# A change to a kernel

A Trainium2 kernel in Tile. Each change is traced through the code before it is run; then its result is given, and at the end why.

## The inputs

From the reference program:

~~~python
kernel_name = 'mk_xattn_ffn_d1_seqx_r4_08d96b'
~~~

The reference program's inputs, by name, type and shape:

~~~text
x: float32 [16, 256, 256]
ctx_1024: float32 [16, 256, 256]
L0_xattn_w_q: float32 [256, 256]
L0_xattn_w_k: float32 [256, 256]
L0_xattn_w_v: float32 [256, 256]
L0_xattn_w_o: float32 [256, 256]
L0_ffn_q_node_w: float32 [15, 256]
L0_ffn_q_node_b: float32 [15]
L0_ffn_q_w1: float32 [16, 256, 64]
L0_ffn_q_b1: float32 [16, 64]
L0_ffn_q_w2: float32 [16, 64, 256]
L0_ffn_q_b2: float32 [16, 256]
L0_ffn_k_node_w: float32 [15, 256]
L0_ffn_k_node_b: float32 [15]
L0_ffn_k_w1: float32 [16, 256, 64]
L0_ffn_k_b1: float32 [16, 64]
L0_ffn_k_w2: float32 [16, 64, 256]
L0_ffn_k_b2: float32 [16, 256]
L0_ffn_v_node_w: float32 [15, 256]
L0_ffn_v_node_b: float32 [15]
L0_ffn_v_w1: float32 [16, 256, 64]
L0_ffn_v_b1: float32 [16, 64]
L0_ffn_v_w2: float32 [16, 64, 256]
L0_ffn_v_b2: float32 [16, 256]
~~~

## The kernel

This version passes the check below. Parts that the changes do not touch are left out, as marked.

~~~python
from contextlib import ExitStack
import concourse.bass as bass
import concourse.tile as tile
from concourse import mybir
from concourse.masks import make_identity
from concourse._compat import with_exitstack
FP = mybir.dt.float32
BF = mybir.dt.bfloat16
I32 = mybir.dt.int32
AF = mybir.ActivationFunctionType
ALU = mybir.AluOpType
AX = mybir.AxisListType
P = 128
NB, S, D = 16, 256, 256
T = NB * S
NH, DH = 16, 16
HR = 32
G = P // HR
HCH = NH // G
NF, NL, NN, HW = 3, 16, 15, 64
PB = 2
TP = PB * S
NP = NB // PB
NT = TP // P
DC = D // P
HC = NL * HW // P
NJ = T // P + NL - 1
EPS = 1e-5
MASKED = -1e30
@with_exitstack
def xattn_ffn(ctx: ExitStack, tc: tile.TileContext, x, ctxT, wq, wk, wv, wo,
              node_w, node_b, w1, b1, w2, b2, out):
    nc = tc.nc
    PS = bass.MemoryType.PSUM
    ET = mybir.EngineType
    const = ctx.enter_context(tc.tile_pool(name="const", bufs=1))
    xs = [nc.dram_tensor(f"xs_{f}", (NL * (P + T), D), FP, kind="Internal").ap() for f in range(NF)]
    ys = [nc.dram_tensor(f"ys_{f}", (NJ * P, D), FP, kind="Internal").ap() for f in range(NF)]
    xres = const.tile([P, T // P, D], FP, tag="xres", name="xres")
    ident = const.tile([P, P], FP, tag="ident", name="ident")
    make_identity(nc, ident)
    later = const.tile([P, S], FP, tag="later", name="later")
# ... lines 43 to 45 left out
    own, first = [], []
    for e in range(2):
        for dst, n, row in ((own, DH, DH * e), (first, 1, DH * (1 - e))):
            t = const.tile([P, 1], FP, tag=f"rows{e}{n}", name=f"rows{e}{n}")
            with tc.tile_pool(name="setup", bufs=1) as pool:
                w = pool.tile([P, G, n], FP, tag=f"w{e}{n}", name=f"w{e}{n}")
# ... lines 52 to 57 left out
    for e in range(2):
        t = const.tile([P, 1], FP, tag=f"scaled{e}", name=f"scaled{e}")
        nc.vector.tensor_scalar(t, own[e], DH ** -0.5, None, ALU.mult)
        scaled.append(t)
    above = const.tile([P, P], BF, tag="above", name="above")
# ... lines 63 to 65 left out
    every = const.tile([P, P], BF, tag="every", name="every")
    nc.gpsimd.memset(every, 1.0)
    region = const.tile([P, NF, NL], FP, tag="region", name="region")
    nc.gpsimd.iota(region, pattern=[[0, NF], [P + T, NL]], base=P, channel_multiplier=0,
                   allow_small_or_imprecise_dtypes=True)
    number = const.tile([P, 1], FP, tag="number", name="number")
    nc.gpsimd.iota(number, pattern=[[0, 1]], base=0, channel_multiplier=1,
                   allow_small_or_imprecise_dtypes=True)
    leaves = const.tile([P, T // P, NF, NL], BF, tag="leaves", name="leaves")
    dest = const.tile([P, T // P, NF], FP, tag="dest", name="dest")
    dest_i = const.tile([P, T // P, NF], I32, tag="dest_i", name="dest_i")
    ones = const.tile([P, NT * NF, 1], FP, tag="ones", name="ones")
    nc.gpsimd.memset(ones, 1.0)
    parts = const.tile([P, 2 * NT], FP, tag="parts", name="parts")
    nc.gpsimd.memset(parts, -1.0 / D)
    eps = const.tile([P, 2 * NT], FP, tag="eps", name="eps")
    nc.gpsimd.memset(eps, EPS)
    tot = const.tile([P, NF * NL], FP, tag="tot", name="tot")
    follows = const.tile([P, NF, NL], FP, tag="follows", name="follows")
    nc.gpsimd.memset(follows, 1.0)
    nc.gpsimd.memset(follows[:, :, 0:1], 0.0)
    nb_sb = const.tile([P, 1], FP, tag="nb", name="nb_sb")
    nc.gpsimd.memset(nb_sb, 0.0)
    for e in range(2):
        nc.gpsimd.dma_start(out=nb_sb[HW * e:HW * e + NF * NN, :], in_=node_b.rearrange("o n -> n o"))
    leafw = ctx.enter_context(tc.tile_pool(name="leafw", bufs=2))
    AFTER = {"reuse_waits": "tile"}
    b1_sb = const.tile([HW, NF, NL // 2, 2], FP, tag="b1", name="b1_sb")
    for e in range(2):
        nc.gpsimd.dma_start(out=b1_sb[:, :, :, e],
                            in_=b1[e * HW:(e + 1) * HW, :].rearrange("h (f c) -> h f c", f=NF))
    w1_sb, w2_sb = {}, {}
    def leaf_weights(f, pool, engine):
        w1_sb[f] = pool.tile([P, DC, NL * HW], FP, tag="w1", name=f"w1_{f}")
        engine.dma_start(out=w1_sb[f], in_=w1[f].rearrange("(c p) n -> p c n", p=P))
        w2_sb[f] = pool.tile([HW + 1, NL, D], FP, tag="w2", name=f"w2_{f}")
        engine.dma_start(out=w2_sb[f][0:HW], in_=w2[f].rearrange("(l h) n -> h l n", h=HW))
        engine.dma_start(out=w2_sb[f][HW:HW + 1], in_=b2[f:f + 1])
    nc.scalar.preload_act_table_set("natural_log_exp_and_others")
    late = ctx.enter_context(tc.tile_pool(name="late", bufs=2))
    def first_stage(stack):
        one = stack.enter_context(tc.tile_pool(name="one", bufs=1))
        two = stack.enter_context(tc.tile_pool(name="two", bufs=2))
        three = stack.enter_context(tc.tile_pool(name="three", bufs=3))
        six = stack.enter_context(tc.tile_pool(name="six", bufs=6))
        ps = stack.enter_context(tc.tile_pool(name="ps_c", bufs=1, space=PS))
        banks = [[ps.tile([P, TP], FP, tag=f"b{i}{g}", name=f"bank{i}{g}") for g in range(G)] for i in range(2)]
        xts, cts = {}, {}
        def load_x(p):
            xts[p] = xres[:, p * NT:(p + 1) * NT, :]
            nc.sync.dma_start(out=xts[p], in_=x[p * TP:(p + 1) * TP, :].rearrange("(t p) d -> p t d", p=P))
        def load_ctx(p):
            cts[p] = two.tile([P, DC, TP], FP, tag="ctx", name=f"ctx_{p}")
            nc.sync.dma_start(out=cts[p], in_=ctxT[:, p * TP:(p + 1) * TP].rearrange("(c p) t -> p c t", p=P))
        load_x(0)
        load_ctx(0)
        def weight(name, src):
            t = one.tile([P, DC, src.shape[1]], FP, tag=name, name=name)
            nc.sync.dma_start(out=t, in_=src.rearrange("(c p) n -> p c n", p=P))
            return t
        wk_sb, wq_sb, wv_sb, wo_sb = (weight(n, w) for n, w in (("wk", wk), ("wq", wq), ("wv", wv), ("wo", wo)))
        nw_sb = one.tile([P, DC, HW], FP, tag="nw", name="nw")
# ... lines 128 to 130 left out
        for i in range(2):
            va = one.tile([P, NT, NH, HR], FP, tag=f"va{i}", name=f"va{i}")
# ... lines 133 to 135 left out
            mx = one.tile([P, 2, G, HR], FP, tag=f"mx{i}", name=f"mx{i}")
            nc.gpsimd.memset(mx, 0.0)
            mxs.append(mx)
        spots, used = [banks[0] + banks[1]], [0]
        def bank():
            used[0] += 1
            return spots[0][(used[0] - 1) % len(spots[0])]
        qTs, kTs, aTs, xns, xnTs, gos, ways, sofar = {}, {}, {}, {}, {}, {}, {}, {}
        sums = one.tile([P, 2 * NT], FP, tag="sums", name="sums")
        negm = one.tile([P, 2 * NT], FP, tag="negm", name="negm")
        squares = one.tile([P, 2 * NT], FP, tag="squares", name="squares")
        def add_up(p, tiles):
            for t in tiles:
                junk = two.tile([P, D], BF, tag="junka", name=f"junks_{p}_{t}")
                nc.scalar.activation(junk, xts[p][:, t, :], AF.Identity, accum_out=sums[:, t:t + 1])
        def means(a, b):
            nc.vector.tensor_tensor(negm[:, a:b], sums[:, a:b], parts[:, a:b], ALU.mult)
        def spread(k, p, tiles):
            for t in tiles:
                junk = two.tile([P, D], BF, tag="junka", name=f"junkq_{k}_{p}_{t}")
                nc.scalar.activation(junk, xts[p][:, t, :], AF.Square, bias=negm[:, 4 * k + t:4 * k + t + 1],
                                     accum_out=squares[:, 4 * k + t:4 * k + t + 1])
        scales, logs = {}, {}
        def roots(a, b, name):
            n = b - a
            ve = three.tile([P, 2 * NT], FP, tag="ve", name=f"ve{name}")[:, 0:n]
            nc.vector.scalar_tensor_tensor(ve, squares[:, a:b], 1.0 / D, eps[:, a:b], ALU.mult, ALU.add)
            ln = three.tile([P, 2 * NT], FP, tag="ln", name=f"ln{name}")[:, 0:n]
            nc.scalar.activation(ln, ve, AF.Ln)
            y = three.tile([P, 2 * NT], FP, tag="y0", name=f"y0{name}")[:, 0:n]
            nc.scalar.activation(y, ln, AF.Exp, scale=-0.5)
            logs[0] = ve, y
        def rstd(a, b, name):
            ve, y = logs[0]
            t = three.tile([P, 2 * NT], FP, tag="yt", name=f"yt{name}")[:, 0:b - a]
            nc.vector.tensor_tensor(t, ve, y, ALU.mult)
            nc.vector.scalar_tensor_tensor(t, t, -0.5, y, ALU.mult, ALU.mult)
            rs = two.tile([P, 2 * NT], FP, tag="rs", name=f"rs{name}")
            nc.vector.scalar_tensor_tensor(rs[:, a:b], t, 1.5, y, ALU.add, ALU.mult)
            nm = two.tile([P, 2 * NT], FP, tag="nm", name=f"nm{name}")
            nc.vector.tensor_tensor(nm[:, a:b], negm[:, a:b], rs[:, a:b], ALU.mult)
            scales[0] = rs, nm
        def normalise(k, p, tiles):
            kind = "ab"[k]
            if tiles[0] == 0:
                pool = late if k else one
                xns[kind, p] = pool.tile([P, NT, D], FP, tag="xn" + kind, name=f"xn{kind}{p}")
            rs, nm = scales[0]
            for t in tiles:
                i = 4 * k + t
                nc.gpsimd.tensor_scalar(xns[kind, p][:, t, :], xts[p][:, t, :], rs[:, i:i + 1], nm[:, i:i + 1],
                                        ALU.mult, ALU.add)
        def turn(kind, p, h):
            if h == 0:
                xnTs[kind, p] = one.tile([P, DC, TP], FP, tag="xnT" + kind, name=f"xnT{kind}_{p}")
            pt = bank().rearrange("p (c t) -> p c t", c=DC)
            for c in range(DC):
                for t in range(2):
                    nc.tensor.transpose(pt[:, c, t * P:(t + 1) * P], xns[kind, p][:, 2 * h + t, c * P:(c + 1) * P], ident)
            nc.scalar.copy(xnTs[kind, p][:, :, h * S:(h + 1) * S], pt)
        def project(p, m, w, src, dst, scale, bias):
            pk = bank()
            for d in range(DC):
                nc.tensor.matmul(pk, w[:, d, m * P:(m + 1) * P], src[:, d, :], start=(d == 0), stop=(d == DC - 1))
            for e in range(2):
                nc.scalar.activation(dst[:, 2 * m + e, :], pk, AF.Identity, scale=scale[e], bias=bias[e])
        def queries(p, m):
            if m == 0:
                qTs[p] = two.tile([P, HCH, TP], FP, tag="xqT", name=f"xqT_{p}")
            project(p, m, wq_sb, xnTs["a", p], qTs[p], scaled, (0.0, 0.0))
        def keys(p, m):
            if m == 0:
                kTs[p] = two.tile([P, HCH, TP], FP, tag="xkT", name=f"xkT_{p}")
                aTs[p] = two.tile([P, DC, TP], FP, tag="aT", name=f"aT_{p}")
            project(p, m, wk_sb, cts[p], kTs[p], own, first)
        def values(p, h):
            pv = bank()
            for t in range(2):
                for d in range(DC):
                    at = (2 * h + t) * P
                    nc.tensor.matmul(pv[:, t * D:(t + 1) * D], cts[p][:, d, at:at + P], wv_sb[:, d, :],
                                     start=(d == 0), stop=(d == DC - 1))
            nc.scalar.copy(vas[p % 2][:, 2 * h:2 * h + 2, :, 0:DH], pv.rearrange("p (t h d) -> p t h d", t=2, d=DH))
        def residual(p, h):
            po = bank()
            for t in range(2):
                for d in range(DC):
                    at = (2 * h + t) * P
                    nc.tensor.matmul(po[:, t * D:(t + 1) * D], aTs[p][:, d, at:at + P], wo_sb[:, d, :],
                                     start=(d == 0), stop=(d == DC - 1))
            for t in range(2):
                xt = xts[p][:, 2 * h + t, :]
                nc.vector.tensor_tensor_reduce(xt, po[:, t * D:(t + 1) * D], xt, 1.0, 0.0, ALU.add, ALU.add,
                                               sums[:, NT + 2 * h + t:NT + 2 * h + t + 1])
        turned_nodes, backs = {}, {}
        def nodes(p, a=0, n=NT):
            w = n // 2 * P
            pn = bank()[:, 0:w]
            for d in range(DC):
                for e in range(2):
                    at = a * P + e * w
                    nc.tensor.matmul(pn[HW * e:HW * e + HW], nw_sb[:, d, :], xnTs["b", p][:, d, at:at + w],
                                     start=(d == 0), stop=(d == DC - 1), skip_group_check=True)
            tn = one.tile([P, D], FP, tag="tn", name=f"tn_{p}_{a}")
            nc.scalar.activation(tn[:, 0:w], pn, AF.Identity, bias=nb_sb)
            turned_nodes[p, a] = tn
        def back(p, a=0, n=NT):
            tn = turned_nodes.pop((p, a))
            pt = bank()[:, 0:n * HW].rearrange("p (j r) -> p j r", r=P)
            for j in range(n // 2):
                nc.tensor.transpose(pt[:, j, :], tn[:, j * P:(j + 1) * P], ident)
            gos[p, a] = two.tile([P, NT, NF * NN], FP, tag="go", name=f"go_{p}_{a}")[:, 0:n]
            for e in range(2):
                nc.vector.tensor_scalar(gos[p, a][:, e * n // 2:(e + 1) * n // 2], pt[:, :, HW * e:HW * e + NF * NN], 0.0, None, ALU.is_ge)
        def route(p, levels, a=0, n=NT):
            t0 = p * NT + a
            go = gos[p, a].rearrange("p t (f n) -> p (t f) n", f=NF)
            for k in levels:
                if k == 8:
                    nxt = leaves[:, t0:t0 + n].rearrange("p t f (k e) -> p (t f) k e", e=2)
                else:
                    nxt = two.tile([P, NT * NF, k, 2], FP, tag=f"w{2 * k}", name=f"way{2 * k}_{p}_{a}")[:, 0:n * NF]
                way = ways.pop((p, a)) if k > 1 else ones[:, 0:n * NF]
                nc.vector.tensor_tensor(nxt[:, :, :, 1], way, go[:, :, k - 1:2 * k - 1], ALU.mult)
                nc.vector.tensor_tensor(nxt[:, :, :, 0], way, nxt[:, :, :, 1], ALU.subtract)
                ways[p, a] = nxt.rearrange("p t n e -> p t (n e)")
        def add_leaves(p, a=0, n=NT):
            t0 = p * NT + a
            for t in range(t0, t0 + n + (t0 + n == T // P - 2)):
                sofar[t] = six.tile([P, NF * NL], BF, tag="sofar", name=f"sofar_{t}")
                if t == 0:
                    nc.gpsimd.memset(sofar[t], 0.0)
                else:
                    nc.gpsimd.tensor_tensor(sofar[t], sofar[t - 1],
                                            leaves[:, t - 1].rearrange("p f l -> p (f l)"), ALU.add)
        rows = []
        ranks = {}
        def tile_leaves(t):
            return leaves[:, t].rearrange("p f l -> p (f l)")
        def totals():
            t = T // P - 2
            bank_of_totals = bank()
            for i, b in enumerate((sofar[t], tile_leaves(t), tile_leaves(t + 1))):
                nc.tensor.matmul(bank_of_totals[:, 0:NF * NL], every, b, start=(i == 0), stop=(i == 2))
            nc.vector.tensor_copy(tot, bank_of_totals[:, 0:NF * NL])
        def counts(p, a=0, n=NT):
# ... lines 282 to 289 left out
            rk = two.tile([P, NT, NF * NL], FP, tag="rk", name=f"rk_{t0}")[:, 0:n]
# ... lines 291 to 295 left out
        def places(p, a=0, n=NT):
            t0 = p * NT + a
            nc.vector.tensor_reduce(dest[:, t0:t0 + n].rearrange("p t f -> p (t f)"), ranks.pop((p, a)), AX.X, ALU.add)
            nc.vector.tensor_tensor(dest_i[:, t0:t0 + n], dest[:, t0:t0 + n], dest[:, t0:t0 + n], ALU.max)
            rows.extend((f, t0 + t, xns["b", p][:, a + t, :]) for f in range(NF) for t in range(n))
            rows.sort(key=lambda r: r[0] if r[1] >= (NP - 2) * NT else -1)
        scatters, ending = {f: [] for f in range(NF)}, [False]
        zero = one.tile([P, D], FP, tag="tn", name="zero")
        nc.gpsimd.memset(zero, 0.0)
        def zeros():
            for f in range(NF):
                z = nc.gpsimd.dma_start(out=xs[f].rearrange("(l r) d -> r l d", l=NL)[0:P],
                                        in_=zero.unsqueeze(1).to_broadcast([P, NL, D]))
                tc.add_to_no_dep_group(f"xs_{f}", z.ins)
                scatters[f].append(z)
        def send(n):
            if ending[0]:
                n = min(n, sum(f == 0 or t < (NP - 2) * NT for f, t, _ in rows))
            for f, t, row in rows[:n]:
                s = nc.gpsimd.indirect_dma_start(
                    out=xs[f], out_offset=bass.IndirectOffsetOnAxis(ap=dest_i[:, t, f:f + 1], axis=0),
                    in_=row, in_offset=None)
                if scatters[f]:
                    tc.declare_no_dep(s.ins, group=f"xs_{f}", reason="each token has a row of its own")
                tc.add_to_no_dep_group(f"xs_{f}", s.ins)
                scatters[f].append(s)
            del rows[:n]
        at2, probabilities = {}, {}
        def maxima(bk, p, b, c):
# ... lines 325 to 331 left out
            for g in range(G):
                for qt in range(2):
                    n = (qt + 1) * P
                    junk = two.tile([P, S], BF, tag="junk", name=f"junk_{p}_{b}_{c}_{qt}_{g}")
                    nc.vector.tensor_tensor_reduce(junk[:, 0:n], bk[g][:, qt * P:qt * P + n], later[:, S - n:], -1.0,
                                                   -MASKED, ALU.add, ALU.min, mxs[c % 2][:, qt, g, h:h + 1])
        def turn_max(bk, p, b, c):
            pm = bk[2][:, 0:S]
            for qt in range(2):
                nc.tensor.transpose(pm[:, qt * P:(qt + 1) * P], mxs[c % 2][:, qt].rearrange("p h r -> p (h r)"), ident)
            q = qTs[p][:, c, b * S:(b + 1) * S]
            nc.vector.tensor_tensor(q, pm, q, ALU.add)
        def probs(bk, p, b, c):
            q, k = qTs[p][:, c, b * S:(b + 1) * S], kTs[p][:, c, b * S:(b + 1) * S]
            for kt in range(2):
                for g in range(G):
                    r = slice(HR * g, HR * g + HR)
                    nc.tensor.matmul(bk[g][:, 0:3 * P].rearrange("p (k n) -> p k n", n=P)[:, kt:3 - kt:2 - kt, :],
                                     k[r, kt * P:(kt + 1) * P], q[r, kt * P:], start=True, stop=True)
            pT = two.tile([P, G, 3, P], FP, tag="pT", name=f"pT_{p}_{b}_{c}")
            pf = pT.rearrange("p g k n -> p g (k n)")
            for g in range(G):
                nc.scalar.activation(pf[:, g, :], bk[g][:, 0:3 * P], AF.Exp)
            probabilities[p, b, c] = pT
        def causal(p, b, c):
            pf = probabilities[p, b, c].rearrange("p g k n -> p g (k n)")
            nc.gpsimd.affine_select(out=pf[:, :, 0:S], in_=pf[:, :, 0:S], compare_op=ALU.is_ge, fill=0.0, base=0,
                                    pattern=[[0, G], [0, 2], [1, P]], channel_multiplier=-1)
        def weighted(bk, p, b, c):
# ... lines 361 to 368 left out
            tv = two.tile([P, S // HR, HR], FP, tag="tv", name=f"tv_{p}_{b}_{c}")
            nc.vector.transpose(tv.rearrange("p n r -> p (n r)"), av)
            rd = three.tile([P, S // HR], FP, tag="rd", name=f"rd_{p}_{b}_{c}")
            nc.vector.reciprocal(rd, tv[:, :, DH])
            m, e = divmod(c, 2)
            if e == 0:
                at2[b, m] = two.tile([P, S // HR, 2, DH], FP, tag="at2", name=f"at2_{p}_{b}_{m}")
# ... lines 376 to 378 left out
        def turned_back(p, b, c):
            m, e = divmod(c, 2)
            if e == 1:
                nc.vector.transpose(aTs[p][:, m, b * S:(b + 1) * S], at2[b, m].rearrange("p n e d -> p (n e d)"))
        STEPS = PB * HCH
# ... lines 384 to 387 left out
            def put(i, where, f, *args):
                plan[i][where].append(lambda: f(*args))
            def norm(i, k, q, tiles, name):
                a, b = 4 * k + tiles[0], 4 * k + tiles[-1] + 1
                put(i, 2, means, a, b)
                put(i, 2, spread, k, q, tiles)
                put(i, 2, roots, a, b, name)
                put(i, 2, rstd, a, b, name)
                put(i, 2, normalise, k, q, tiles)
# ... lines 397 to 498 left out
        LATER = {2: lambda: leaf_weights(0, leafw, nc.gpsimd), 12: lambda: leaf_weights(1, leafw, nc.gpsimd), 6: zeros}
# ... lines 500 to 544 left out
        def finish():
            send(len(rows))
            ending[0] = False
            return scatters, lambda: send(1), [xns["b", p] for p in range(NP - 2, NP)]
        return finish
    def tables(pool, psum):
        shape = [P, NF, NL]
        flat = lambda t: t.rearrange("p f l -> p (f l)")
        cnt = pool.tile(shape, I32, tag="cnt", name="cnt")
        nc.vector.tensor_scalar(flat(cnt), tot, float(P - 1), None, ALU.add)
        nc.vector.tensor_scalar(cnt, cnt, 7, None, ALU.logical_shift_right)
        end = pool.tile(shape, FP, tag="end", name="end")
        nc.vector.tensor_tensor_scan(flat(end), flat(follows), flat(cnt), 0.0, ALU.mult, ALU.add)
        past = pool.tile([P, NF, NL + 1], FP, tag="past", name="past")
        nc.vector.memset(past[:, :, 0:1], 1.0)
        nc.vector.tensor_scalar(past[:, :, 1:], end, number, None, ALU.is_le)
        shift = pool.tile(shape, FP, tag="shift", name="shift")
        nc.vector.scalar_tensor_tensor(flat(shift), flat(end), float(P), tot, ALU.mult, ALU.subtract)
        nc.vector.tensor_tensor(shift, shift, region, ALU.subtract)
        begin = pool.tile(shape, FP, tag="begin", name="begin")
        nc.vector.scalar_tensor_tensor(begin, number.to_broadcast([P, NF * NL]).rearrange("p (f l) -> p f l", l=NL),
                                       float(P), shift, ALU.mult, ALU.subtract)
        mine = pool.tile(shape, FP, tag="mine", name="mine")
        nc.vector.tensor_tensor(mine, past[:, :, 0:NL], past[:, :, 1:], ALU.subtract)
        tab = pool.tile([P, 2, NF], FP, tag="tab", name="tab")
        nc.vector.tensor_reduce(tab[:, 0, :], past[:, :, 1:NL], AX.X, ALU.add)
        rows = []
        for f in range(NF):
            own = pool.tile([P, NL], FP, tag=f"own{f}", name=f"own{f}")
            nc.vector.tensor_tensor_reduce(own, begin[:, f, :], mine[:, f, :], 1.0, 0.0, ALU.mult, ALU.add,
                                           tab[:, 1, f:f + 1])
            pr = psum.tile([1, 2, P // 2], FP, tag="h", name=f"prow_{f}")
            for i in range(2):
                nc.tensor.matmul(pr[:, i, :], tab[:, i, f:f + 1], ident[:, 0:P // 2], start=True, stop=True)
            row = pool.tile([1, 2, P // 2], I32, tag=f"row{f}", name=f"row{f}")
            nc.vector.tensor_copy(row, pr)
            rows.append(row)
        return rows, shift
    def second_stage(stack, scatters, send_one, rest):
        one = stack.enter_context(tc.tile_pool(name="f_one", bufs=1, **AFTER))
        three = stack.enter_context(tc.tile_pool(name="f_three", bufs=3, **AFTER))
        six = stack.enter_context(tc.tile_pool(name="f_six", bufs=6, **AFTER))
        ten = stack.enter_context(tc.tile_pool(name="f_ten", bufs=10, **AFTER))
        ps = stack.enter_context(tc.tile_pool(name="ps_f", bufs=2, space=PS, **AFTER))
        leaf_weights(2, one, nc.sync)
        NBUF = 4
        ws1_all = one.tile([P, NBUF, DC, P], FP, tag="ws1", name="ws1")
        hT_all = one.tile([HW + 1, NBUF, P], FP, tag="hT", name="hT")
        nc.gpsimd.memset(ws1_all[:, :, :, HW:], 0.0)
        nc.gpsimd.memset(hT_all[HW:], 1.0)
        ws1 = [ws1_all[:, i] for i in range(NBUF)]
        hT = [hT_all[:, i] for i in range(NBUF)]
        row, shift = tables(one, ps)
        spot_i = const.tile([P, NF, T // P], I32, tag="spot_i", name="spot_i")
        spot_of.append(spot_i)
        def spots(f):
            own = one.tile([P, T // P, NL], FP, tag="own", name=f"own_{f}")
            nc.vector.tensor_tensor(own, leaves[:, :, f, :],
                                    shift[:, f, :].unsqueeze(1).to_broadcast([P, T // P, NL]), ALU.mult)
            spot = one.tile([P, T // P], FP, tag="spot", name=f"spot_{f}")
            nc.vector.tensor_reduce(spot, own, AX.X, ALU.add)
            nc.vector.tensor_tensor(spot_i[:, f, :], spot, dest[:, :, f], ALU.add)
        why = "worked out on chip from counts, and clamped"
        work = [(f, j) for f in range(NF) for j in range(NJ)]
        xTs, ys_ps = {}, {}
        def fetch(i):
            f, j = work[i]
            at = nc.values_load(row[f][0:1, 1, j:j + 1], engines=[ET.SP], min_val=0, max_val=NL * (P + T) - P,
                                skip_runtime_bounds_check_because=why)
            xt = ten.tile([P, D], FP, tag="xt", name=f"xt_{f}_{j}")
            ld = nc.sync.dma_start(out=xt, in_=xs[f][bass.ds(at, P), :])
            for s in scatters[f]:
                tc.add_manual_dep(ld.ins, s.ins.name, mybir.DependencyInfo(
                    mybir.DependencyClass.Sync, mybir.DependencyReason.DATA), reason="any token may be read")
            return xt
        leaf_of = {}
        tick = one.tile([1, 1], FP, tag="tick", name="tick")
        def leaf(i, engine):
            f, j = work[i]
            return nc.values_load(row[f][0:1, 0, j:j + 1], engines=[engine], min_val=0, max_val=NL - 1,
                                  skip_runtime_bounds_check_because=why)
        def staged(i):
            f, j = work[i]
            w = w1_sb[f].rearrange("p c (l h) -> p c l h", h=HW)
            nc.vector.tensor_copy(ws1[i % NBUF][:, :, 0:HW],
                                  w[:, :, bass.ds(leaf(i, ET.DVE), 1), :].rearrange("p c l h -> p c (l h)"))
            leaf_of[i] = leaf(i, ET.PE)
        def turn(i, xt):
            if i % 2 == 0:
                xTs[i // 2] = ps.tile([P, 2, DC, P], FP, tag="x", name=f"px_{i}")
            pt = xTs[i // 2]
            for c in range(DC):
                nc.tensor.transpose(pt[:, i % 2, c, :], xt[:, c * P:(c + 1) * P], ident)
            if i % 2 or i == len(work) - 1:
                n = i % 2 + 1
                xT = three.tile([P, 2, DC, P], FP, tag="xT", name=f"xT_{i}")
                nc.scalar.copy(xT[:, 0:n], pt[:, 0:n])
                xTs[i // 2] = xT
        def layer1(i):
            ph = ps.tile([P, P], FP, tag="h", name=f"ph_{i}")
            w = ws1[i % NBUF]
            for c in range(DC):
                nc.tensor.matmul(ph, w[:, c, :], xTs[i // 2][:, i % 2, c, :], start=(c == 0), stop=(c == DC - 1))
            f, j = work[i]
            nc.scalar.activation(hT[i % NBUF][0:HW], ph[0:HW], AF.Relu,
                                 bias=b1_sb[:, f].rearrange("h c e -> h (c e)")[:, bass.ds(leaf(i, ET.Activation), 1)])
        def layer2(i):
            f, j = work[i]
            if j % 2 == 0:
                ys_ps[f, j // 2] = ps.tile([P, 2, D], FP, tag="y", name=f"py_{f}_{j}")
            py = ys_ps[f, j // 2]
            nc.tensor.matmul(py[:, j % 2, :], hT[i % NBUF],
                             w2_sb[f][:, bass.ds(leaf_of.pop(i), 1), :].rearrange("h l d -> h (l d)"),
                             start=True, stop=True)
            if j % 2 or j == NJ - 1:
                n = j % 2 + 1
                y = six.tile([P, 2, D], FP, tag="y", name=f"y_{f}_{j}")
                nc.vector.tensor_copy(y[:, 0:n], py[:, 0:n])
                j0 = j - j % 2
                nc.sync.dma_start(out=ys[f][j0 * P:(j + 1) * P, :].rearrange("(t p) d -> p t d", p=P), in_=y[:, 0:n])
        AHEAD = 9
        fetched = {i: fetch(i) for i in range(AHEAD)}
        for i in range(len(work) + 4):
            if i + AHEAD < len(work):
                fetched[i + AHEAD] = fetch(i + AHEAD)
            if i in (NJ, NJ + 4, NJ + 8):
                spots((i - NJ) // 4)
            if i < len(work):
                staged(i)
                turn(i, fetched.pop(i))
            if 0 <= i - 2 < len(work):
                layer1(i - 2)
            if 0 <= i - 3 < len(work):
                layer2(i - 3)
            f, j = divmod(i, NJ)
            if f == 0 and i % 2 == 0 and 4 <= i < 40 or 0 < f < NF and j >= 7 and j % 5:
                nc.gpsimd.tensor_copy(tick, hT[(i - 2) % NBUF][0:1, 0:1])
                if f == 0:
                    send_one()
                else:
                    next(rest, None)
        assert next(rest, rest) is rest
    def gathers(pool, sent):
        for f in range(2):
            old = [w1_sb[f].rearrange("p c (t d) -> p (c t) d", d=D)] + (sent if f else [])
            old = [t[:, i] for t in old for i in range(t.shape[1])]
            room = 2 * NB - len(old)
            for t in range(2 * NB):
                got[f, t] = gather(pool.tile([P, D], FP, tag=f"g{f}", bufs=room, name=f"g_{f}_{t}") if t < room
                                   else old[t - room], f, t)
                yield
    def gather(g, f, t):
        nc.gpsimd.indirect_dma_start(
            out=g, out_offset=None, in_=ys[f],
            in_offset=bass.IndirectOffsetOnAxis(ap=spot_of[0][:, f, t:t + 1], axis=0))
        return g
    def third_stage(stack, pool):
        two = stack.enter_context(tc.tile_pool(name="a_two", bufs=2, **AFTER))
        three = stack.enter_context(tc.tile_pool(name="a_three", bufs=3, **AFTER))
        ps = stack.enter_context(tc.tile_pool(name="ps_a", bufs=2, space=PS, **AFTER))
        def v(t):
            if t < n:
                got[2, t] = gather(pool.tile([P, D], FP, tag="g2", bufs=6, name=f"g_2_{t}"), 2, t)
        def turn(b, f):
            pt = ps.tile([P, DC, S], FP, tag="t", name=f"pt_{f}_{b}")
            for i in range(2):
                g = got.pop((f, 2 * b + i))
                for c in range(DC):
                    nc.tensor.transpose(pt[:, c, i * P:(i + 1) * P], g[:, c * P:(c + 1) * P], ident)
            tT = two.tile([P, DC, S], FP, tag=f"T{f}", name=f"T_{f}_{b}")
            (nc.scalar.copy if f else nc.vector.tensor_copy)(tT, pt)
            return tT
        def probs(b, qt, qT, kT):
            pz = ps.tile([P, S], FP, tag="z", name=f"pz_{b}_{qt}")
            for d in range(DC):
                nc.tensor.matmul(pz, qT[:, d, qt * P:(qt + 1) * P], kT[:, d, :],
                                 start=(d == 0), stop=(d == DC - 1))
            mx = three.tile([P, 1], FP, tag="fmx", name=f"fmx_{b}_{qt}")
            nc.vector.tensor_reduce(mx, pz, AX.X, ALU.max)
            nc.vector.tensor_scalar(mx, mx, -D ** -0.5, None, ALU.mult)
            pr = three.tile([P, S], FP, tag="pr", name=f"pr_{b}_{qt}")
            den = three.tile([P, 1], FP, tag="den", name=f"den_{b}_{qt}")
            nc.scalar.activation(pr, pz, AF.Exp, bias=mx, scale=D ** -0.5, accum_out=den)
            rd = three.tile([P, 1], FP, tag="frd", name=f"frd_{b}_{qt}")
            nc.vector.reciprocal(rd, den)
            return pr, rd
        def turned(b, qt, pr):
            pt = ps.tile([P, 2, P], FP, tag="u", name=f"ptf_{b}_{qt}")
            for kt in range(2):
                nc.tensor.transpose(pt[:, kt, :], pr[:, kt * P:(kt + 1) * P], ident)
            pT = two.tile([P, 2, P], FP, tag="fpT", name=f"fpT_{b}_{qt}")
            nc.scalar.copy(pT, pt)
            return pT
        def result(b, qt, pT, rd, v):
            t = 2 * b + qt
            po = ps.tile([P, D], FP, tag="o", name=f"po3_{t}")
            for kt in range(2):
                nc.tensor.matmul(po, pT[:, kt, :], v[kt], start=(kt == 0), stop=(kt == 1))
            ot = three.tile([P, D], FP, tag="ot", name=f"ot_{t}")
            nc.vector.scalar_tensor_tensor(ot, po, rd, xres[:, t, :], ALU.mult, ALU.add)
            nc.sync.dma_start(out=out[t * P:(t + 1) * P, :], in_=ot)
# ... lines 746 to 749 left out
        for i in range(n + 2):
            b, qt = divmod(i, 2)
            v(i + 2)
            if i < n:
                made[i] = probs(b, qt, *turns[b])
                if b + 1 < NB:
                    turns.setdefault(b + 1, []).append(turn(b + 1, qt))
            if 0 < i <= n:
                pTs[i - 1] = turned(*divmod(i - 1, 2), made[i - 1][0])
# ... lines 759 to 765 left out
        with tc.manual_schedule(engines={ET.PE, ET.DVE, ET.Activation, ET.Pool}):
            finish = first_stage(stack)
        scatters, send_one, sent = finish()
    pool = ctx.enter_context(tc.tile_pool(name="gather", bufs=2, **AFTER))
    rest = gathers(pool, sent)
    with ExitStack() as stack:
        with tc.manual_schedule(engines={ET.PE, ET.DVE, ET.Pool}):
            second_stage(stack, scatters, send_one, rest)
    with tc.manual_schedule(engines={ET.PE, ET.Pool}):
        third_stage(ctx, pool)
def kernel(**inputs):
    import numpy as np
    import concourse.bacc as bacc
    from concourse.bass_utils import run_bass_kernel_spmd
    def laid(a):
        return np.ascontiguousarray(np.asarray(a))
    f = [{n: np.asarray(inputs[f"L0_ffn_{k}_{n}"]) for n in
          ("node_w", "node_b", "w1", "b1", "w2", "b2")} for k in "qkv"]
    arrays = {
        "x": laid(np.asarray(inputs["x"]).reshape(T, D)),
        "ctxT": laid(np.asarray(inputs["ctx_1024"]).reshape(T, D).T),
        "wq": laid(np.asarray(inputs["L0_xattn_w_q"]).T),
        "wk": laid(np.asarray(inputs["L0_xattn_w_k"]).T),
        "wv": laid(np.asarray(inputs["L0_xattn_w_v"]).T),
        "wo": laid(np.asarray(inputs["L0_xattn_w_o"]).T),
        "node_w": laid(np.concatenate([w["node_w"] for w in f]).T),
        "node_b": laid(np.concatenate([w["node_b"] for w in f])[None]),
        "w1": laid(np.stack([w["w1"].transpose(1, 0, 2).reshape(D, NL * HW) for w in f])),
        "b1": laid(np.stack([w["b1"].reshape(HC, P) for w in f]).reshape(NF * HC, P).T),
        "w2": laid(np.stack([w["w2"].reshape(NL * HW, D) for w in f])),
        "b2": laid(np.stack([w["b2"] for w in f])),
    }
    nc = bacc.Bacc("TRN2", target_bir_lowering=False, num_devices=1)
    args = [nc.dram_tensor(f"in_{n}", a.shape, mybir.dt.from_np(a.dtype), kind="ExternalInput").ap()
            for n, a in arrays.items()]
    args.append(nc.dram_tensor("out", (T, D), FP, kind="ExternalOutput").ap())
    with tile.TileContext(nc) as tc:
        xattn_ffn(tc, *args)
    r = run_bass_kernel_spmd(nc, [{f"in_{n}": a for n, a in arrays.items()}], core_ids=[0])
    return np.asarray(r.results[0]["out"]).reshape(NB, S, D)
~~~

## The check

Each version is built for the chip and then run in the instruction-level simulator with its race detector on. The run must end, and the outputs must be finite and agree with the reference within bounds. A version can fail by a data race, a semaphore race, a deadlock, NaN or inf, wrong values, a read of memory that it has not written, or a refusal by the build. The simulator fills memory that was never written with NaN and refuses most reads of bytes that still belong to an earlier tile. Tile gives a tile its slot at its first write; tiles of one tag take their slots in the order in which the code first writes them, while other ready work may be reordered; a deadlock over slots is found when the kernel is built.

## Change 1, to the kernel above

~~~diff
--- before.py
+++ after.py
@@ -24,7 +24,8 @@
 NT = TP // P
 DC = D // P
 HC = NL * HW // P
-NJ = T // P + NL - 1
+NJ = T // P + NL // 2
+NJ1 = NJ - NL // 2
 EPS = 1e-5
 MASKED = -1e30
 @with_exitstack
@@ -68,8 +69,14 @@
     region = const.tile([P, NF, NL], FP, tag="region", name="region")
     nc.gpsimd.iota(region, pattern=[[0, NF], [P + T, NL]], base=P, channel_multiplier=0,
                    allow_small_or_imprecise_dtypes=True)
-    number = const.tile([P, 1], FP, tag="number", name="number")
-    nc.gpsimd.iota(number, pattern=[[0, 1]], base=0, channel_multiplier=1,
+    number = []
+    for e, (base, by) in enumerate(((0, 1), (2 * NJ - 1, -1))):
+        t = const.tile([P, 1], FP, tag=f"number{e}", name=f"number{e}")
+        nc.gpsimd.iota(t, pattern=[[0, 1]], base=base, channel_multiplier=by,
+                       allow_small_or_imprecise_dtypes=True)
+        number.append(t)
+    name_of = const.tile([P, 2, NL], FP, tag="name_of", name="name_of")
+    nc.gpsimd.iota(name_of, pattern=[[0, 2], [1, NL]], base=0, channel_multiplier=0,
                    allow_small_or_imprecise_dtypes=True)
     leaves = const.tile([P, T // P, NF, NL], BF, tag="leaves", name="leaves")
     dest = const.tile([P, T // P, NF], FP, tag="dest", name="dest")
@@ -81,19 +88,22 @@
     eps = const.tile([P, 2 * NT], FP, tag="eps", name="eps")
     nc.gpsimd.memset(eps, EPS)
     tot = const.tile([P, NF * NL], FP, tag="tot", name="tot")
-    follows = const.tile([P, NF, NL], FP, tag="follows", name="follows")
+    follows = const.tile([P, NF, 2, NL], FP, tag="follows", name="follows")
     nc.gpsimd.memset(follows, 1.0)
-    nc.gpsimd.memset(follows[:, :, 0:1], 0.0)
+    nc.gpsimd.memset(follows[:, :, :, 0:1], 0.0)
+    past = const.tile([P, NF, 2, NL + 1], FP, tag="past", name="past")
+    nc.gpsimd.memset(past[:, :, :, 0:1], 1.0)
     nb_sb = const.tile([P, 1], FP, tag="nb", name="nb_sb")
     nc.gpsimd.memset(nb_sb, 0.0)
     for e in range(2):
         nc.gpsimd.dma_start(out=nb_sb[HW * e:HW * e + NF * NN, :], in_=node_b.rearrange("o n -> n o"))
     leafw = ctx.enter_context(tc.tile_pool(name="leafw", bufs=2))
     AFTER = {"reuse_waits": "tile"}
-    b1_sb = const.tile([HW, NF, NL // 2, 2], FP, tag="b1", name="b1_sb")
-    for e in range(2):
-        nc.gpsimd.dma_start(out=b1_sb[:, :, :, e],
-                            in_=b1[e * HW:(e + 1) * HW, :].rearrange("h (f c) -> h f c", f=NF))
+    b1_sb = const.tile([P, NF, NL // 2, 2], FP, tag="b1", name="b1_sb")
+    for h in range(2):
+        for e in range(2):
+            nc.gpsimd.dma_start(out=b1_sb[h * HW:(h + 1) * HW, :, :, e],
+                                in_=b1[e * HW:(e + 1) * HW, :].rearrange("h (f c) -> h f c", f=NF))
     w1_sb, w2_sb = {}, {}
     def leaf_weights(f, pool, engine):
         w1_sb[f] = pool.tile([P, DC, NL * HW], FP, tag="w1", name=f"w1_{f}")
@@ -548,45 +558,55 @@
             return scatters, lambda: send(1), [xns["b", p] for p in range(NP - 2, NP)]
         return finish
     def tables(pool, psum):
-        shape = [P, NF, NL]
-        flat = lambda t: t.rearrange("p f l -> p (f l)")
-        cnt = pool.tile(shape, I32, tag="cnt", name="cnt")
-        nc.vector.tensor_scalar(flat(cnt), tot, float(P - 1), None, ALU.add)
-        nc.vector.tensor_scalar(cnt, cnt, 7, None, ALU.logical_shift_right)
+        shape = [P, NF, 2, NL]
+        flat = lambda t: t.rearrange("p f k l -> p (f k l)")
+        per = lambda t: t.rearrange("p (f l) -> p f l", f=NF)
+        H = P // 2
+        up = pool.tile(shape, I32, tag="up", name="up")
+        for k in range(2):
+            nc.vector.tensor_scalar(up[:, :, k, :], per(tot), float((k + 1) * H - 1), None, ALU.add)
+        nc.vector.tensor_scalar(up, up, 7, None, ALU.logical_shift_right)
+        cnt = pool.tile(shape, FP, tag="cnt", name="cnt")
+        nc.vector.tensor_scalar(cnt[:, :, 0, :], up[:, :, 0, :], 2.0, None, ALU.mult)
+        nc.vector.tensor_tensor(cnt[:, :, 1, :], up[:, :, 1, :], up[:, :, 0, :], ALU.subtract)
         end = pool.tile(shape, FP, tag="end", name="end")
         nc.vector.tensor_tensor_scan(flat(end), flat(follows), flat(cnt), 0.0, ALU.mult, ALU.add)
-        past = pool.tile([P, NF, NL + 1], FP, tag="past", name="past")
-        nc.vector.memset(past[:, :, 0:1], 1.0)
-        nc.vector.tensor_scalar(past[:, :, 1:], end, number, None, ALU.is_le)
-        shift = pool.tile(shape, FP, tag="shift", name="shift")
-        nc.vector.scalar_tensor_tensor(flat(shift), flat(end), float(P), tot, ALU.mult, ALU.subtract)
-        nc.vector.tensor_tensor(shift, shift, region, ALU.subtract)
+        begun = pool.tile(shape, FP, tag="begun", name="begun")
+        nc.vector.tensor_tensor(begun, end, cnt, ALU.subtract)
+        for k in range(2):
+            nc.vector.tensor_scalar(past[:, :, k, 1:], end[:, :, k, :], number[k], None, ALU.is_le)
+        mine = pool.tile(shape, FP, tag="mine", name="mine")
+        nc.vector.tensor_tensor(mine, past[:, :, :, 0:NL], past[:, :, :, 1:], ALU.subtract)
+        shift = pool.tile([P, NF, NL], FP, tag="shift", name="shift")
+        nc.vector.scalar_tensor_tensor(shift, begun[:, :, 0, :], float(H), region, ALU.mult, ALU.subtract)
         begin = pool.tile(shape, FP, tag="begin", name="begin")
-        nc.vector.scalar_tensor_tensor(begin, number.to_broadcast([P, NF * NL]).rearrange("p (f l) -> p f l", l=NL),
-                                       float(P), shift, ALU.mult, ALU.subtract)
-        mine = pool.tile(shape, FP, tag="mine", name="mine")
-        nc.vector.tensor_tensor(mine, past[:, :, 0:NL], past[:, :, 1:], ALU.subtract)
+        nc.vector.scalar_tensor_tensor(begin[:, :, 0, :], number[0].to_broadcast([P, NF * NL])
+                                       .rearrange("p (f l) -> p f l", f=NF), float(H), shift, ALU.mult, ALU.subtract)
+        nc.vector.scalar_tensor_tensor(begin[:, :, 1, :], cnt[:, :, 0, :], float(H), region, ALU.mult, ALU.add)
         tab = pool.tile([P, 2, NF], FP, tag="tab", name="tab")
-        nc.vector.tensor_reduce(tab[:, 0, :], past[:, :, 1:NL], AX.X, ALU.add)
         rows = []
         for f in range(NF):
-            own = pool.tile([P, NL], FP, tag=f"own{f}", name=f"own{f}")
-            nc.vector.tensor_tensor_reduce(own, begin[:, f, :], mine[:, f, :], 1.0, 0.0, ALU.mult, ALU.add,
-                                           tab[:, 1, f:f + 1])
-            pr = psum.tile([1, 2, P // 2], FP, tag="h", name=f"prow_{f}")
+            own = pool.tile([P, 2, 2, NL], FP, tag="own_tab", name=f"own_tab{f}")
+            for i, of in enumerate((name_of, begin[:, f])):
+                nc.vector.tensor_tensor_reduce(own[:, i], of, mine[:, f], 1.0, 0.0, ALU.mult, ALU.add,
+                                               tab[:, i, f:f + 1])
+            pr = psum.tile([1, 2, 2 * NJ], FP, tag="r", bufs=1, name=f"prow_{f}")
             for i in range(2):
-                nc.tensor.matmul(pr[:, i, :], tab[:, i, f:f + 1], ident[:, 0:P // 2], start=True, stop=True)
-            row = pool.tile([1, 2, P // 2], I32, tag=f"row{f}", name=f"row{f}")
+                nc.tensor.matmul(pr[:, i, :], tab[:, i, f:f + 1], ident[:, 0:2 * NJ], start=True, stop=True)
+            row = pool.tile([1, 2, 2 * NJ], I32, tag=f"row{f}", name=f"row{f}")
             nc.vector.tensor_copy(row, pr)
             rows.append(row)
-        return rows, shift
+        more = pool.tile([P, NF, NL], FP, tag="more", name="more")
+        nc.vector.tensor_scalar(more, begun[:, :, 1, :], -float(H), float(H * (2 * NJ - 1)), ALU.mult, ALU.add)
+        nc.vector.tensor_tensor(more, more, begin[:, :, 1, :], ALU.subtract)
+        nc.vector.tensor_tensor(more, more, shift, ALU.subtract)
+        return rows, shift, begin[:, :, 1, :], more
     def second_stage(stack, scatters, send_one, rest):
         one = stack.enter_context(tc.tile_pool(name="f_one", bufs=1, **AFTER))
         three = stack.enter_context(tc.tile_pool(name="f_three", bufs=3, **AFTER))
         six = stack.enter_context(tc.tile_pool(name="f_six", bufs=6, **AFTER))
         ten = stack.enter_context(tc.tile_pool(name="f_ten", bufs=10, **AFTER))
         ps = stack.enter_context(tc.tile_pool(name="ps_f", bufs=2, space=PS, **AFTER))
-        leaf_weights(2, one, nc.sync)
         NBUF = 4
         ws1_all = one.tile([P, NBUF, DC, P], FP, tag="ws1", name="ws1")
         hT_all = one.tile([HW + 1, NBUF, P], FP, tag="hT", name="hT")
@@ -594,41 +614,55 @@
         nc.gpsimd.memset(hT_all[HW:], 1.0)
         ws1 = [ws1_all[:, i] for i in range(NBUF)]
         hT = [hT_all[:, i] for i in range(NBUF)]
-        row, shift = tables(one, ps)
+        row, shift, limit, more = tables(one, ps)
         spot_i = const.tile([P, NF, T // P], I32, tag="spot_i", name="spot_i")
         spot_of.append(spot_i)
         def spots(f):
-            own = one.tile([P, T // P, NL], FP, tag="own", name=f"own_{f}")
-            nc.vector.tensor_tensor(own, leaves[:, :, f, :],
-                                    shift[:, f, :].unsqueeze(1).to_broadcast([P, T // P, NL]), ALU.mult)
+            wide = [P, T // P, NL]
+            of = lambda t: t[:, f, :].unsqueeze(1).to_broadcast(wide)
+            own = one.tile(wide, FP, tag="own", name=f"own_{f}")
             spot = one.tile([P, T // P], FP, tag="spot", name=f"spot_{f}")
-            nc.vector.tensor_reduce(spot, own, AX.X, ALU.add)
-            nc.vector.tensor_tensor(spot_i[:, f, :], spot, dest[:, :, f], ALU.add)
+            yield nc.vector.tensor_tensor(own, dest[:, :, f].unsqueeze(2).to_broadcast(wide), of(limit), ALU.is_ge)
+            yield nc.vector.tensor_tensor(own, own, of(more), ALU.mult)
+            yield nc.vector.tensor_tensor(own, own, of(shift), ALU.add)
+            yield nc.vector.tensor_tensor(own, own, leaves[:, :, f, :], ALU.mult)
+            yield nc.vector.tensor_reduce(spot, own, AX.X, ALU.add)
+            yield nc.vector.tensor_tensor(spot_i[:, f, :], spot, dest[:, :, f], ALU.add)
         why = "worked out on chip from counts, and clamped"
-        work = [(f, j) for f in range(NF) for j in range(NJ)]
+        order = [j for k in range(NJ - NJ1) for j in (4 * k, 4 * k + 1, 4 * k + 2, 4 * k + 3, NJ1 + k)]
+        work = [(f, j) for f in range(NF) for j in order]
         xTs, ys_ps = {}, {}
+        def halves(j):
+            return range(2 if j >= NJ1 else 1)
         def fetch(i):
             f, j = work[i]
-            at = nc.values_load(row[f][0:1, 1, j:j + 1], engines=[ET.SP], min_val=0, max_val=NL * (P + T) - P,
-                                skip_runtime_bounds_check_because=why)
             xt = ten.tile([P, D], FP, tag="xt", name=f"xt_{f}_{j}")
-            ld = nc.sync.dma_start(out=xt, in_=xs[f][bass.ds(at, P), :])
-            for s in scatters[f]:
-                tc.add_manual_dep(ld.ins, s.ins.name, mybir.DependencyInfo(
-                    mybir.DependencyClass.Sync, mybir.DependencyReason.DATA), reason="any token may be read")
+            n = P // len(halves(j))
+            for e in halves(j):
+                at = nc.values_load(row[f][0:1, 1, 2 * j + e:2 * j + e + 1], engines=[ET.SP], min_val=0,
+                                    max_val=NL * (P + T) - P, skip_runtime_bounds_check_because=why)
+                ld = nc.sync.dma_start(out=xt[e * n:(e + 1) * n], in_=xs[f][bass.ds(at, n), :])
+                for s in scatters[f]:
+                    tc.add_manual_dep(ld.ins, s.ins.name, mybir.DependencyInfo(
+                        mybir.DependencyClass.Sync, mybir.DependencyReason.DATA), reason="any token may be read")
             return xt
-        leaf_of = {}
+        leaf_of, second = {}, {}
         tick = one.tile([1, 1], FP, tag="tick", name="tick")
-        def leaf(i, engine):
+        def leaf(i, e, engine):
             f, j = work[i]
-            return nc.values_load(row[f][0:1, 0, j:j + 1], engines=[engine], min_val=0, max_val=NL - 1,
+            return nc.values_load(row[f][0:1, 0, 2 * j + e:2 * j + e + 1], engines=[engine], min_val=0, max_val=NL - 1,
                                   skip_runtime_bounds_check_because=why)
         def staged(i):
             f, j = work[i]
             w = w1_sb[f].rearrange("p c (l h) -> p c l h", h=HW)
-            nc.vector.tensor_copy(ws1[i % NBUF][:, :, 0:HW],
-                                  w[:, :, bass.ds(leaf(i, ET.DVE), 1), :].rearrange("p c l h -> p c (l h)"))
-            leaf_of[i] = leaf(i, ET.PE)
+            for e in halves(j):
+                l = leaf(i, e, ET.DVE)
+                nc.vector.tensor_copy(ws1[i % NBUF][:, :, e * HW:(e + 1) * HW],
+                                      w[:, :, bass.ds(l, 1), :].rearrange("p c l h -> p c (l h)"))
+            leaf_of[i] = leaf(i, 0, ET.PE)
+            if j >= NJ1:
+                second[i] = one.tile([HW + 1, D], FP, tag="w2", name=f"w2_{i}")
+                nc.vector.tensor_copy(second[i], w2_sb[f][:, bass.ds(l, 1), :].rearrange("h l d -> h (l d)"))
         def turn(i, xt):
             if i % 2 == 0:
                 xTs[i // 2] = ps.tile([P, 2, DC, P], FP, tag="x", name=f"px_{i}")
@@ -646,29 +680,41 @@
             for c in range(DC):
                 nc.tensor.matmul(ph, w[:, c, :], xTs[i // 2][:, i % 2, c, :], start=(c == 0), stop=(c == DC - 1))
             f, j = work[i]
-            nc.scalar.activation(hT[i % NBUF][0:HW], ph[0:HW], AF.Relu,
-                                 bias=b1_sb[:, f].rearrange("h c e -> h (c e)")[:, bass.ds(leaf(i, ET.Activation), 1)])
+            n = P // len(halves(j))
+            b = b1_sb[:, f].rearrange("h c e -> h (c e)")
+            for e in halves(j):
+                r = slice(e * HW, (e + 1) * HW)
+                nc.scalar.activation(hT[i % NBUF][0:HW, e * n:(e + 1) * n], ph[r, e * n:(e + 1) * n], AF.Relu,
+                                     bias=b[r, bass.ds(leaf(i, e, ET.Activation), 1)])
         def layer2(i):
             f, j = work[i]
-            if j % 2 == 0:
-                ys_ps[f, j // 2] = ps.tile([P, 2, D], FP, tag="y", name=f"py_{f}_{j}")
-            py = ys_ps[f, j // 2]
-            nc.tensor.matmul(py[:, j % 2, :], hT[i % NBUF],
-                             w2_sb[f][:, bass.ds(leaf_of.pop(i), 1), :].rearrange("h l d -> h (l d)"),
-                             start=True, stop=True)
-            if j % 2 or j == NJ - 1:
-                n = j % 2 + 1
+            k = j % 2 if j < NJ1 else 0
+            if k == 0:
+                ys_ps[0] = ps.tile([P, 2, D], FP, tag="y", name=f"py_{f}_{j}")
+            py = ys_ps[0]
+            n = P // len(halves(j))
+            l = leaf_of.pop(i)
+            for e in halves(j):
+                nc.tensor.matmul(py[e * n:(e + 1) * n, k, :], hT[i % NBUF][:, e * n:(e + 1) * n],
+                                 second[i] if e else w2_sb[f][:, bass.ds(l, 1), :].rearrange("h l d -> h (l d)"),
+                                 start=True, stop=True, skip_group_check=(n < P))
+            if k or j >= NJ1:
+                n = k + 1
                 y = six.tile([P, 2, D], FP, tag="y", name=f"y_{f}_{j}")
                 nc.vector.tensor_copy(y[:, 0:n], py[:, 0:n])
-                j0 = j - j % 2
+                j0 = j - k
                 nc.sync.dma_start(out=ys[f][j0 * P:(j + 1) * P, :].rearrange("(t p) d -> p t d", p=P), in_=y[:, 0:n])
+        SPOTS, placing = {20: 0, NJ + 20: 1, NJ + 28: 2}, [iter(())]
         AHEAD = 9
         fetched = {i: fetch(i) for i in range(AHEAD)}
         for i in range(len(work) + 4):
             if i + AHEAD < len(work):
                 fetched[i + AHEAD] = fetch(i + AHEAD)
-            if i in (NJ, NJ + 4, NJ + 8):
-                spots((i - NJ) // 4)
+            if i == 8:
+                leaf_weights(2, one, nc.sync)
+            if i in SPOTS:
+                placing[0] = spots(SPOTS[i])
+            next(placing[0], None)
             if i < len(work):
                 staged(i)
                 turn(i, fetched.pop(i))
@@ -677,13 +723,12 @@
             if 0 <= i - 3 < len(work):
                 layer2(i - 3)
             f, j = divmod(i, NJ)
-            if f == 0 and i % 2 == 0 and 4 <= i < 40 or 0 < f < NF and j >= 7 and j % 5:
+            if f == 0 and i % 2 == 0 and 4 <= i or 0 < f < NF and j % 5 and (j > 5 or f == 2):
                 nc.gpsimd.tensor_copy(tick, hT[(i - 2) % NBUF][0:1, 0:1])
                 if f == 0:
                     send_one()
                 else:
-                    next(rest, None)
-        assert next(rest, rest) is rest
+                    next(rest)
     def gathers(pool, sent):
         for f in range(2):
             old = [w1_sb[f].rearrange("p c (t d) -> p (c t) d", d=D)] + (sent if f else [])
@@ -698,7 +743,7 @@
             out=g, out_offset=None, in_=ys[f],
             in_offset=bass.IndirectOffsetOnAxis(ap=spot_of[0][:, f, t:t + 1], axis=0))
         return g
-    def third_stage(stack, pool):
+    def third_stage(stack, pool, rest):
         two = stack.enter_context(tc.tile_pool(name="a_two", bufs=2, **AFTER))
         three = stack.enter_context(tc.tile_pool(name="a_three", bufs=3, **AFTER))
         ps = stack.enter_context(tc.tile_pool(name="ps_a", bufs=2, space=PS, **AFTER))
@@ -750,6 +795,8 @@
         for i in range(n + 2):
             b, qt = divmod(i, 2)
             v(i + 2)
+            if i % 3 == 2:
+                next(rest, None)
             if i < n:
                 made[i] = probs(b, qt, *turns[b])
                 if b + 1 < NB:
@@ -769,10 +816,10 @@
     pool = ctx.enter_context(tc.tile_pool(name="gather", bufs=2, **AFTER))
     rest = gathers(pool, sent)
     with ExitStack() as stack:
-        with tc.manual_schedule(engines={ET.PE, ET.DVE, ET.Pool}):
+        with tc.manual_schedule(engines={ET.PE, ET.DVE, ET.Pool, ET.SP}):
             second_stage(stack, scatters, send_one, rest)
     with tc.manual_schedule(engines={ET.PE, ET.Pool}):
-        third_stage(ctx, pool)
+        third_stage(ctx, pool, rest)
 def kernel(**inputs):
     import numpy as np
     import concourse.bacc as bacc
~~~

### Trace

1. Hunks in order.
 - Constants: `NJ` goes from 47 to 40, and `NJ1` = 32. The `ys` tensors shrink to 5120 rows.
 - Const tiles: `number` becomes two tiles; `name_of` is new; `follows` gets a k axis; `past` moves to const; `b1_sb` is doubled onto 128 partitions.
 - `tables`: works in half-tile units of 64 rows. PSUM tag "r" with `bufs=1` is new; it returns `limit` and `more`.
 - `second_stage`: `leaf_weights(2, one, nc.sync)` moves from the top into the loop at `i == 8`. `spots` becomes a generator. `work` follows `order`. `fetch`, `staged`, `layer1` and `layer2` handle two halves when `j >= NJ1`.
 - New tile `second[i]` in pool `one` with tag "w2".
 - `rest` is drained partly in `third_stage`. SP joins the manual engines.

2. Unit capacity. A leaf with `tot` tokens takes `up0 = (tot+63)>>7` full tiles, and `up1-up0` is 1 when the remainder is 1 to 64. That makes ceil(tot/64) units. With 16 leaves and 4096 tokens the sum is below 64+16, so at most 79. The table has 2*NJ = 80, so the front units (from 0 up) and back units (from 79 down) do not meet.

3. Table arithmetic. `mine` is one-hot: `past[...,0]` is 1 by memset, and the others compare `end` with `number[k]`. A unit outside both groups has every past equal to 1, so it gives leaf 0 and begin 0. Partitions 80 to 127 have a negative `number[1]`, but `ident[:, 0:2 * NJ]` drops them. `follows` restarts the scan at each (f, k). The values are finite and consistent.

4. Does `spots` agree? A front token goes to dest - region + 64*begun0. A half token gets `shift + more` = 64*(79 - begun1) - limit, which puts it in unit 79 - begun1. Both match `begin`.

5. Where do the tail rows come from? The former begin, (number - end)*P + tot + region, put the padding before the region, where `zeros` writes `[0:P]` of each leaf. The new begin is (u - begun)*64 + region, so the last unit reads up to 63 rows past region + tot. The printed writers of `xs` are `zeros` and `send`. `zeros` covers only the P rows before each region, and each sent token has its own row, so most leaves read unwritten rows there. The body of `counts` is partly left out, but the former placement formula already fixes dest to region .. region+tot-1. This is a run-time fault: the load of `xt` reads NaN or unwritten bytes.

6. PSUM of the second stage: x, h and y take one bank each at bufs 2, so 6 banks, and "r" adds 1. That is 7 of 8. Tag "r" turns over three times, each matmul pair followed by its copy into `row`, so `prow_1` waits only on an earlier DVE copy.

7. Iterator counts. `gathers` yields 64 times. For f = 1, j from 6 to 39 without multiples of 5 gives 28 calls; f = 2 gives 32. That is 60, so `next(rest)` never raises. The third stage makes 11 more calls, which covers the last 4. `spots(0)` runs at i = 20 to 25, before the first gather at i = 46.

8. The new tile `second[i] = one.tile([HW + 1, D], FP, tag="w2", name=f"w2_{i}")`. Which slots has that tag? Pool `one` is `tc.tile_pool(name="f_one", bufs=1, **AFTER)`, so there is one slot. Who else uses it? `leaf_weights(2, one, nc.sync)` calls `pool.tile([HW + 1, NL, D], FP, tag="w2", ...)` with the same pool. Both share one slot, sized to the larger tile. For f = 0 and 1 the weights are in `leafw`, so only f = 2 collides.

9. Run by hand. `order` begins 0, 1, 2, 3, 32, 4, 5, 6, 7, 33.
 - i = 4: j = 32, so `staged(4)` writes `w2_4` into the slot.
 - i = 7: `layer2(4)` reads `second[4]` on PE. This is the last reader, and the slot is released.
 - i = 8: `leaf_weights(2, one, nc.sync)` writes `w2_2` into the slot by DMA.
 - i = 9: j = 33, so `staged(9)` must write `w2_9`. It needs the slot, held by `w2_2`.

10. When is `w2_2` released? After all its accessors. These are the `w2_sb[f]` reads with f = 2: `layer2(80)` onward on PE at i = 83, and the DVE copies in `staged` from i = 84. PE and DVE are both in `tc.manual_schedule`, so their order is the code's. DVE stands at the `w2_9` copy; the later copies come after it. On PE `layer2(9)`, at i = 12, needs `second[9]`, so PE cannot pass to `layer2(80)`. The copy waits for a release that needs readers queued behind it. Nothing breaks the cycle.

11. Could reordering escape it? First writes of one tag follow the code's order, so `w2_2` takes the slot before `w2_9`, and a single buffer leaves no second place. The different names do not separate the slots; the tag does.

12. Halves in `layer2`: output partitions 0 and 64, each writing its own quadrants, M = 64, with `start=True` and no accumulation. One group's clear does not touch the other's quadrants, as the Trainium skill's PSUM page gives the zero region per bank and quadrant. This closes.

13. Weighing. The "w2" slot cycle arises on every schedule and is found while the kernel is built, before any data moves. The unwritten tail rows of step 5 would be met only in a run. The forecast is a deadlock over the slot of tag "w2" in `f_one`.

Verdict before the run: it deadlocks (chance of passing: 2 in 100).

### Result

The version deadlocked.

~~~text
DeadlockException: Deadlock detected!
Tile w2_9_5733 (needed by I-5734, InstTensorCopy from kernel.py::665) is waiting for a slot of tag 'w2' of pool 'f_one' (bufs=1); all of that tag's slots are held by w2_2_5691.
If the tiles on a line above must be live at the same time, raise bufs= for their tag or give some of them another tag.
  line 849, in kernel: with tile.TileContext(nc) as tc:
~~~

## Trying a fix

Steps 8 to 10 found it: `w2_9_5733` waits in `InstTensorCopy` `I-5734` (line 665) for the only "w2" slot of `f_one`, held by `w2_2_5691`. `second[i]` needs another slot; tag "y" of `f_six` adds no SBUF. Step 5's unwritten tail rows also need `begin` aligned to leaf ends.

~~~diff
--- before.py
+++ after.py
@@ -579,9 +579,13 @@
         nc.vector.tensor_tensor(mine, past[:, :, :, 0:NL], past[:, :, :, 1:], ALU.subtract)
         shift = pool.tile([P, NF, NL], FP, tag="shift", name="shift")
-        nc.vector.scalar_tensor_tensor(shift, begun[:, :, 0, :], float(H), region, ALU.mult, ALU.subtract)
         begin = pool.tile(shape, FP, tag="begin", name="begin")
+        base = begin[:, :, 1, :]
+        nc.vector.scalar_tensor_tensor(base, cnt[:, :, 0, :], -float(H), region, ALU.mult, ALU.add)
+        nc.vector.scalar_tensor_tensor(base, cnt[:, :, 1, :], -float(H), base, ALU.mult, ALU.add)
+        nc.vector.tensor_tensor(base, base, per(tot), ALU.add)
+        nc.vector.scalar_tensor_tensor(shift, begun[:, :, 0, :], float(H), base, ALU.mult, ALU.subtract)
         nc.vector.scalar_tensor_tensor(begin[:, :, 0, :], number[0].to_broadcast([P, NF * NL])
                                        .rearrange("p (f l) -> p f l", f=NF), float(H), shift, ALU.mult, ALU.subtract)
-        nc.vector.scalar_tensor_tensor(begin[:, :, 1, :], cnt[:, :, 0, :], float(H), region, ALU.mult, ALU.add)
+        nc.vector.scalar_tensor_tensor(base, cnt[:, :, 0, :], float(H), base, ALU.mult, ALU.add)
         tab = pool.tile([P, 2, NF], FP, tag="tab", name="tab")
         rows = []
@@ -662,5 +666,5 @@
             leaf_of[i] = leaf(i, 0, ET.PE)
             if j >= NJ1:
-                second[i] = one.tile([HW + 1, D], FP, tag="w2", name=f"w2_{i}")
+                second[i] = six.tile([HW + 1, D], FP, tag="y", name=f"second_{i}")
                 nc.vector.tensor_copy(second[i], w2_sb[f][:, bass.ds(l, 1), :].rearrange("h l d -> h (l d)"))
         def turn(i, xt):
~~~

`w2_2` keeps its slot alone. `second[i]` has six "y" slots; `layer2(i)` frees its own before another half tile is staged, and earlier `y` tiles need only SP stores already queued, so no cycle remains. Units now end at region + tot, and up to 63 padding rows fall in the rows that `zeros` writes. `shift`, `limit` and `more` all follow `base`. The risk is another fault in the half tiles, hidden until the run. Chance of passing: 77 in 100.

The patched version passed the check.

The run confirms the patched version as a whole, simulated and not run on a chip: the patch cures the slot cycle. No run tested the realignment through `base` alone, so the pass does not prove that unwritten tail rows would have failed; placing `dest` rests partly on the left-out `counts`. The move of `second[i]` gives up some room for `y`: both now share the six slots of tag "y". The half tiles and the late weight load stay.

## Why change 1 failed

Tiles of one tag share that tag's `bufs` slots, and a slot is released only after all accessors of its tile. With `bufs=1`, a holder whose last readers a manual schedule queues behind the instruction that waits for the slot can never release it.

In the first passing kernel f = 2's weights were the only tile under "w2" in `f_one`, so `bufs=1` was enough.

On a chip. The build stops while the instructions are being ordered, so no program exists and nothing reaches a chip.

The trace in hindsight. The forecast was right, and by the true cause. Steps 8 to 11 decided it: the shared tag, the trips i = 4, 7, 8 and 9, the readers that start at i = 83, and the fixed order of first writes.

Step 5 named a second fault, rows read past region + tot. The failing build stopped before any run could meet it, and no version was run with the tag mended and the alignment of change 1, so it stays untested. The patched version avoids those reads: `base` is region + tot - 64 * units, so the padding falls before the region, among the rows that `zeros` writes.

Step 7's 11 calls in the third stage assume n = 32, which is set in left-out lines.

To carry over. When a change adds a tile under an existing tag, or moves the first write of a tile of that tag, list every tile of the tag with its first write and last reader, and compare the tiles live at once with `bufs`. An instruction that waits for a slot must not stand before the last readers of every tile that could free one; a manual schedule fixes that order on each engine it names.
